# Layer 0 edge groups and block finishing: the last full group of chunks becomes two half groups, with the last two blocks instead of three finished after the loop

A Trainium2 kernel in raw Bass, reviewed for correctness before it was run.

## The reference

~~~python
import numpy as np
import jax
import jax.numpy as jnp
def _softmax(x, axis=-1):
    return jax.nn.softmax(x, axis=axis)
def _gelu(x):
    return jax.nn.gelu(x, approximate=True)
def _silu(x):
    return jax.nn.silu(x)
def _sigmoid(x):
    return jax.nn.sigmoid(x)
def _layernorm(x, axis=-1, eps=1e-05):
    m = jnp.mean(x, axis=axis, keepdims=True)
    v = jnp.var(x, axis=axis, keepdims=True)
    return (x - m) / jnp.sqrt(v + eps)
def _scatter_add(tgt, idx, src, axis=0):
    return tgt.at[idx].add(src)
def _segment_sum(src, seg, n):
    return jax.ops.segment_sum(src, seg, n)
kernel_name = 'mk_gnn_preln_d2_gnn_r8_1e8d78'
def setup_inputs(seed: int=0):
    np.random.seed(seed)
    _w = jnp.asarray
    def _rec_inputs():
        import jax
        import jax.numpy as jnp
        _gk = jax.random.key(seed)
        x = -0.0001126 + 1 * jax.random.normal(jax.random.fold_in(_gk, 1), (3750, 256), jnp.float32)
        src = jax.random.randint(jax.random.fold_in(_gk, 2), (120000,), 0, 3750, jnp.int32)
        dst = jnp.minimum((3750 * jax.random.uniform(jax.random.fold_in(_gk, 3), (120000,)) ** 2.0).astype(jnp.int32), 29999)
        _o = jnp.argsort(dst, stable=True)
        src = src[_o]
        dst = dst[_o]
        edge_type_8 = jax.random.randint(jax.random.fold_in(_gk, 12), (120000,), 0, 8, jnp.int32)
        return (x, src, dst, edge_type_8)
    x, src, dst, edge_type_8 = _rec_inputs()
    def _L0_gnn_setup():
        import jax, jax.numpy as jnp
        import numpy as np
        N_NODES = 3750
        N_EDGES = 60000
        IN_FEAT = 256
        OUT_FEAT = 256
        N_RELS = 8
        N_HEADS = 4
        HEAD_DIM = OUT_FEAT // N_HEADS
        LEAKY_SLOPE = 0.2
        key = jax.random.key(seed)
        ks = jax.random.split(key, 8)
        inputs = jax.random.normal(ks[0], (N_NODES, IN_FEAT), dtype=jnp.float32)
        conv_weights = jax.random.normal(ks[1], (N_RELS, N_HEADS, IN_FEAT, HEAD_DIM), dtype=jnp.float32) * (1.0 / np.sqrt(IN_FEAT))
        attn_l = jax.random.normal(ks[2], (N_RELS, N_HEADS, HEAD_DIM), dtype=jnp.float32) * 0.1
        attn_r = jax.random.normal(ks[3], (N_RELS, N_HEADS, HEAD_DIM), dtype=jnp.float32) * 0.1
        h_bias = jax.random.normal(ks[4], (OUT_FEAT,), dtype=jnp.float32) * 0.02
        edge_src = jax.random.randint(ks[5], (N_EDGES,), 0, N_NODES, dtype=jnp.int32)
        edge_dst = jax.random.randint(ks[6], (N_EDGES,), 0, N_NODES, dtype=jnp.int32)
        edge_type = jax.random.randint(ks[7], (N_EDGES,), 0, N_RELS, dtype=jnp.int32)
        return {'inputs': inputs, 'conv_weights': conv_weights, 'attn_l': attn_l, 'attn_r': attn_r, 'h_bias': h_bias, 'edge_src': edge_src, 'edge_dst': edge_dst, 'edge_type': edge_type}
    _L0_gnn_all = _L0_gnn_setup()
    _L0_gnn_in = {k: v for k, v in _L0_gnn_all.items() if k in ('conv_weights', 'attn_l', 'attn_r', 'h_bias')}
    del _L0_gnn_all
    def _L1_gnn_setup():
        import jax, jax.numpy as jnp
        import numpy as np
        N_NODES = 2500
        N_EDGES = 80000
        D = 256
        N_RELS = 8
        N_BASES = 4
        LN_EPS = 1e-05
        key = jax.random.key(seed)
        ks = jax.random.split(key, 8)
        node_feats = jax.random.normal(ks[0], (N_NODES, D), dtype=jnp.float32)
        src = jax.random.randint(ks[1], (N_EDGES,), 0, N_NODES, dtype=jnp.int32)
        dst = jax.random.randint(ks[2], (N_EDGES,), 0, N_NODES, dtype=jnp.int32)
        edge_types = jax.random.randint(ks[3], (N_EDGES,), 0, N_RELS, dtype=jnp.int32)
        basis = jax.random.normal(ks[4], (N_BASES, D, D), dtype=jnp.float32) * (1.0 / np.sqrt(D))
        comp = jax.random.normal(ks[5], (N_RELS, N_BASES), dtype=jnp.float32) * (1.0 / np.sqrt(N_BASES))
        loop_w = jax.random.normal(ks[6], (D, D), dtype=jnp.float32) * (1.0 / np.sqrt(D))
        h_bias = jnp.zeros((D,), dtype=jnp.float32)
        ln_gamma = jnp.ones((D,), dtype=jnp.float32)
        ln_beta = jnp.zeros((D,), dtype=jnp.float32)
        return {'node_feats': node_feats, 'src': src, 'dst': dst, 'edge_types': edge_types, 'basis': basis, 'comp': comp, 'loop_w': loop_w, 'h_bias': h_bias, 'ln_gamma': ln_gamma, 'ln_beta': ln_beta}
    _L1_gnn_all = _L1_gnn_setup()
    _L1_gnn_in = {k: v for k, v in _L1_gnn_all.items() if k in ('basis', 'comp', 'loop_w', 'h_bias', 'ln_gamma', 'ln_beta')}
    del _L1_gnn_all
    return {'x': x, 'src': src, 'dst': dst, 'edge_type_8': edge_type_8, 'L0_gnn_conv_weights': _L0_gnn_in['conv_weights'], 'L0_gnn_attn_l': _L0_gnn_in['attn_l'], 'L0_gnn_attn_r': _L0_gnn_in['attn_r'], 'L0_gnn_h_bias': _L0_gnn_in['h_bias'], 'L1_gnn_basis': _L1_gnn_in['basis'], 'L1_gnn_comp': _L1_gnn_in['comp'], 'L1_gnn_loop_w': _L1_gnn_in['loop_w'], 'L1_gnn_h_bias': _L1_gnn_in['h_bias'], 'L1_gnn_ln_gamma': _L1_gnn_in['ln_gamma'], 'L1_gnn_ln_beta': _L1_gnn_in['ln_beta']}
def reference(x, src, dst, edge_type_8, L0_gnn_conv_weights, L0_gnn_attn_l, L0_gnn_attn_r, L0_gnn_h_bias, L1_gnn_basis, L1_gnn_comp, L1_gnn_loop_w, L1_gnn_h_bias, L1_gnn_ln_gamma, L1_gnn_ln_beta):
    import jax
    import jax.numpy as jnp
    def _L0_gnn_ref(inputs, conv_weights, attn_l, attn_r, h_bias, edge_src, edge_dst, edge_type):
        import jax, jax.numpy as jnp
        import numpy as np
        N_NODES = 3750
        N_EDGES = 60000
        IN_FEAT = 256
        OUT_FEAT = 256
        N_RELS = 8
        N_HEADS = 4
        HEAD_DIM = OUT_FEAT // N_HEADS
        LEAKY_SLOPE = 0.2
        feat_all = jnp.einsum('ni,rhid->rnhd', inputs, conv_weights)
        feat_src_e = feat_all[edge_type, edge_src]
        feat_dst_e = feat_all[edge_type, edge_dst]
        el = jnp.sum(feat_src_e * attn_l[edge_type], axis=-1)
        er = jnp.sum(feat_dst_e * attn_r[edge_type], axis=-1)
        e = jax.nn.leaky_relu(el + er, negative_slope=LEAKY_SLOPE)
        m = jax.ops.segment_max(e, edge_dst, num_segments=N_NODES)
        ex = jnp.exp(e - m[edge_dst])
        denom = jax.ops.segment_sum(ex, edge_dst, num_segments=N_NODES)
        alpha = ex / denom[edge_dst]
        h = jax.ops.segment_sum(alpha[..., None] * feat_src_e, edge_dst, num_segments=N_NODES)
        h = h.reshape(N_NODES, OUT_FEAT) + h_bias
        return h
    def _L1_gnn_ref(node_feats, src, dst, edge_types, basis, comp, loop_w, h_bias, ln_gamma, ln_beta):
        import jax, jax.numpy as jnp
        import numpy as np
        N_NODES = 2500
        N_EDGES = 80000
        D = 256
        N_RELS = 8
        N_BASES = 4
        LN_EPS = 1e-05
        W = jnp.einsum('rb,bio->rio', comp, basis)
        h_all = jnp.einsum('ni,rio->nro', node_feats, W)
        msgs = h_all[src, edge_types]
        agg = jax.ops.segment_sum(msgs, dst, num_segments=node_feats.shape[0])
        rgcn_out = agg + node_feats @ loop_w + h_bias
        h = jax.nn.gelu(rgcn_out + node_feats, approximate=False)
        mu = jnp.mean(h, axis=-1, keepdims=True)
        var = jnp.mean(jnp.square(h - mu), axis=-1, keepdims=True)
        return (h - mu) * jax.lax.rsqrt(var + LN_EPS) * ln_gamma + ln_beta
    h = jnp.maximum(_layernorm(x, axis=-1), 0.0)
    x = x + _L0_gnn_ref(h, L0_gnn_conv_weights, L0_gnn_attn_l, L0_gnn_attn_r, L0_gnn_h_bias, src, dst, edge_type_8)
    h = jnp.maximum(_layernorm(x, axis=-1), 0.0)
    x = x + _L1_gnn_ref(h, src, dst, edge_type_8, L1_gnn_basis, L1_gnn_comp, L1_gnn_loop_w, L1_gnn_h_bias, L1_gnn_ln_gamma, L1_gnn_ln_beta)
    return x
_drawn_inputs = setup_inputs
def setup_inputs(seed=0):
    import zlib
    import numpy as np
    out = dict(_drawn_inputs(seed))
    spreads = {'L1_gnn_h_bias': (0.0, 0.455), 'L1_gnn_ln_gamma': (1.0, 0.2), 'L1_gnn_ln_beta': (0.0, 0.1)}
    factors = {'L0_gnn_h_bias': 2.68}
    for name, (base, spread) in spreads.items():
        noise = np.random.default_rng([zlib.crc32(name.encode()), seed]).standard_normal(out[name].shape)
        drawn = base * np.exp(spread * noise) if base else spread * noise
        out[name] = jnp.asarray(drawn.astype(out[name].dtype))
    for name, factor in factors.items():
        out[name] = (out[name] * factor).astype(out[name].dtype)
    return out
~~~

## The kernel before

This version passed the check below.

Parts that the change does not touch are left out, as marked.

~~~python
from contextlib import ExitStack
import concourse.bass as bass
import numpy as np
from concourse import mybir
N, E, D, NREL, NH, HD = 3750, 120000, 256, 8, 4, 64
NB = 30
TAIL = N - (NB - 1) * 128
PAIRS = (E + NB * 255) // 256
CH = 2 * PAIRS
G = 32
KT = -(-CH // 128)
PAD = KT * 128 - CH
GROUPS = [(PAD, G - PAD)] + [(k, G) for k in range(G, KT * 128, G)]
SLOTS = E // 128 + NB
TWOS = (SLOTS - NB) // 2 * 2
END1 = G + TWOS
GROUPS1 = [(k, min(G, END1 - k)) for k in range(0, END1, G)]
UNITS = [(k, 1) for k in range(G - (SLOTS - TWOS), G)] + [(k, 2) for k in range(G, END1, 2)]
ENT = 2 * NB + 3
ENDS = [(3 * i, 3 * i + 3, 3 * i + 4, 3 * i + 5, 3 * i + 6) for i in range(8)] + [
    (24, 26, 27, 28, 29), (26, 27, 29, 29, None), (27, NB, 30, None, None)]
ER, EC = 125, 960
PARTS = (slice(0, 112), slice(112, ER))
EP = E + 128
ROW0 = D + NH
WIDE = NREL * (ROW0 + NH)
CW = 424
FAR = 1048576.0
NEG = -1e30
CUT = 1e31
BIG = float(2.0**100)
F32, I32, BF16, FR = mybir.dt.float32, mybir.dt.int32, mybir.dt.bfloat16, mybir.dt.float32r
UPPER = -4096
ND = 5
CUTS = 15
SIGNS = 21
TURN = 25
EASED = 15
ALU = mybir.AluOpType
ACT = mybir.ActivationFunctionType
AX = mybir.AxisListType.X
VE, SE, SYE = mybir.EngineType.DVE, mybir.EngineType.Activation, mybir.EngineType.SP
def program(nc, x, src, dst, et, w0, al, ar, hb0, basis, comp, loopw, hb1, gam, bet, out):
    tab0 = nc.dram_tensor("tab0", [NB * 128 * NREL, ROW0], F32).ap()
    tab1 = nc.dram_tensor("tab1", [NB * 128 * NREL, D], F32).ap()
    w1d = nc.dram_tensor("w1d", [128, 2, 2048], F32).ap()
    xn = nc.dram_tensor("xn", [NB, 128, D], F32).ap()
    tab1p = tab1.rearrange("(q r) f -> q (r f)", r=NREL)
    sdst = nc.dram_tensor("sdst", [EP, 1], F32).ap()
    skey = nc.dram_tensor("skey", [EP, 1], F32).ap()
    okey = nc.dram_tensor("okey", [E], F32).ap()
    place = nc.dram_tensor("place", [N, 1], F32).ap()
    dlt = nc.dram_tensor("dlt", [KT * 128, 128], BF16).ap()
    typ = nc.dram_tensor("typ", [KT * 128, 128], BF16).ap()
    qd = nc.dram_tensor("qd", [KT * 128, 127], F32).ap()
    maskd = nc.dram_tensor("maskd", [6, KT, 4, 4, G], F32).ap()
    rtot = nc.dram_tensor("rtot", [ER], F32).ap()
    ctx = ExitStack()
    with ctx:
        def sb(name, shape, dt=F32):
            return ctx.enter_context(nc.sbuf_tensor(name, shape, dt))
        def sem(name):
            return ctx.enter_context(nc.semaphore(name))
        def over(name, shape, dt, at):
            return nc.alloc_sbuf_tensor_at(name, shape, dt, offset=at)[tuple(slice(None) for _ in shape)]
        X = sb("X", [128, NB, D])
        acc_at = nc.sbuf_base
        x_at = acc_at - 4 * NB * D
        ACC = sb("ACC", [128, NB * ROW0])
        z_at = nc.sbuf_base
        Z = sb("Z", [128, 2 * G * ROW0])
        FE = Z.rearrange("p (s k f) -> p s k f", s=2, f=ROW0)
        STF = Z[:, 0:2 * NREL * ROW0].rearrange("p (s n) -> p s n", s=2)
        ST = Z[:, 0:2 * NREL * ROW0].rearrange("p (s r f) -> p s r f", s=2, f=ROW0)
        z0 = 2 * NREL * ROW0
        W0 = Z[:, z0:z0 + 4096].rearrange("p (c n) -> p c n", c=2)
        BAS = Z[:, z0 + 4096:z0 + 6144].rearrange("p (c b o) -> p c b o", c=2, b=4)
        PRD = Z[:, z0 + 6144:z0 + 8192]
        oh_at = nc.sbuf_base
        OHZ = sb("OHZ", [128, 2 * G * 128])
        OH = OHZ.rearrange("p (s k d) -> p s k d", s=2, d=128)
        ERB = ACC[:, 6656:6656 + NB * 32]
        DLB = OHZ[:, G * 128:].bitcast(BF16).rearrange("p (s k e) -> p s k e", s=2, e=128)
        ALR = (OHZ[:, 4800:6848], Z[:, z0 + 4096:z0 + 6144])
        DN, SN, TN, KN, JN = (OHZ[0:ER, EC * i:EC * (i + 1)] for i in range(5))
        TK = OHZ[:, 4800:5824].rearrange("p (t e) -> p t e", e=128)
        TL = OHZ[:, 5824:6848].rearrange("p (t e) -> p t e", e=128)
        H = OHZ[:, 6848:7360].rearrange("p (s f) -> p s f", s=2)
        MR = OHZ[0:48, 7360:7872].rearrange("p (g h k) -> p g h k", g=4, h=4)
# ... lines 90 to 92 left out
        DL = sb("DL", [128, KT * 128], BF16)
        KI = sb("KI", [128, KT * 128], I32)
        td_at = nc.sbuf_base
        TD = sb("TD", [128, KT, 128])
        TY = TD[:, :, :].rearrange("p t e -> p (t e)").bitcast(BF16).rearrange("p (s c) -> p s c", s=2)
        iob = sb("iob", [128, 128])
        IDX = sb("IDX", [128, 130])
# ... lines 100 to 108 left out
        WH = over("wh0", [128, 2, WIDE], FR, acc_at)
        WX = over("wx0", [128, 2, WIDE], FR, z_at + 4 * z0 + 32768)
        HX = over("hx0", [128, 2, 2, 256], FR, acc_at + 8 * WIDE)
        W1 = over("w1", [128, 2, 2048], F32, x_at)
        ST1 = over("st1", [128, 4, 512], F32, x_at + 16384)
        XB = over("xb", [128, 2, D], F32, x_at + 24576)
        HT = over("ht", [128, 2, 128], F32, x_at + 26624)
        LWS = over("lws", [128, 2, D], F32, x_at + 27648)
        HB0 = over("hb0s", [128, D], F32, x_at + 29696)
        HB1 = over("hb1s", [1, D], F32, wex_at)
        HXA = over("hxa", [128, 2, ND, 256], FR, dl_at)
        ELB = sb("ELB", [128, ND, 32])
        MT = ACC[:, 5632:7680]
# ... lines 122 to 153 left out
        ERM = sb("ERM", [128, 1024])
        TLB = ERM[:, 0:512].bitcast(BF16).rearrange("p (t e) -> p t e", e=128)
        TYB = ERM[:, 512:1024].bitcast(BF16).rearrange("p (t e) -> p t e", e=128)
        ERG = sb("ERG", [128, G // 2, 96], BF16)
        TI = OHZ[:, 1920:2944].bitcast(I32).rearrange("p (t e) -> p t e", e=128)
# ... lines 159 to 165 left out
        TDF = TD[:, :, :].rearrange("p t e -> p (t e)")
# ... lines 167 to 170 left out
        EV = sb("EV", [128, G * 4])
        E2 = sb("E2", [128, G * 4])
        QQ = sb("QQ", [128, 129])
        FBW = sb("FBW", [128, 2, 128])
        FW, BW = FBW[:, 0, :], FBW[:, 1, :]
        MXZ = sb("MXZ", [128, 2, 128])
        MX, ZR = MXZ[:, 0, :], MXZ[:, 1, :]
        EX = sb("EX", [128, 128])
        HTL = HT, FBW, MXZ
        PK = sb("PK", [128, 2])
        RV = sb("RV", [1, 2, 128])
        MK = sb("MK", [1, 6, 128])
        MA = sb("MA", [128, 6, KT])
        MB = sb("MB", [128, 4, KT])
        MC = sb("MC", [128, 2, KT])
        sf = sb("sf", [1, 128])
        tb = sb("tb", [1, 128])
        CF = sb("CF", [1, 2, 128])
        CC = sb("CC", [128, 2])
# ... lines 190 to 201 left out
        PB = [ctx.enter_context(nc.psum_tensor(f"PB{i}", [128, 512], F32)) for i in range(8)]
# ... lines 203 to 205 left out
        def sort_if_needed(e):
# ... lines 207 to 225 left out
            def piece(i, second):
# ... lines 227 to 249 left out
                if second:
                    link(e.tensor_tensor(pos, cnt, rank, ALU.add))
                    link(e.tensor_copy(qn[:, 1:2], pos))
                    at = bass.IndirectOffsetOnAxis(ap=qn[:, 1:2], axis=0)
                    e.indirect_dma_start(sdst, at, dcf, None).then_inc(q_p[second], 16)
                    e.indirect_dma_start(skey, at, key, None).then_inc(q_p[second], 16)
                    hold(q_p[second], (i + 1) * 32)
                hold(q_s[second], (i + 1) * 16)
# ... lines 258 to 297 left out
        s_m, s_w1p, s_er, s_dp, s_nx, s_mt, s_mr = (sem(f"s_{n}") for n in ("m", "w1p", "er", "dp", "nx", "mt", "mr"))
        s_sc, s_ty, s_es, s_oh, s_pick, s_eg = (sem(f"s_{n}") for n in ("sc", "ty", "es", "oh", "pick", "eg"))
        s_e2, s_et, s_pk, s_row, s_cf, s_cc = (sem(f"s_{n}") for n in ("e2", "et", "pk", "row", "cf", "cc"))
        s_z, s_fx, s_mx, s_zr, s_xr, s_wt, s_fm1, s_ff, s_ef = (
# ... lines 302 to 326 left out
        d_fe = [[sem(f"d_fe{i}{j}") for j in range(4)] for i in range(2)]
        d_wj = sem("d_wj")
        d_out = sem("d_out")
        d_rows = sem("d_rows")
        NG = len(GROUPS)
        full = (NB - 1) * 128
        XS = ((0, 2), (2, 6), (6, 14), (14, 22), (22, NB - 1))
        NORMS = [(0, 2), (2, 3), (3, 6)] + [(a, a + 3) for a in range(6, NB, 3)]
        NPAIR = CH // 2
        NUNIT = len(UNITS)
        FIN = len(NORMS) + 1
        VISITS = KT // 2
        def x_of(k):
            return next((i for i, (a, b) in enumerate(XS) if k < b), len(XS))
        def norm_of(b):
            return next(i for i, (a, c) in enumerate(NORMS) if b < c) + 1
        def hx_of(b, i):
            return HXA[:, i, b, :] if b < ND else HX[:, i, b % 2, :]
        def product_no(b, j):
            if b < ND:
                return 4 * b + j + 1 if j < 4 else 4 * ND + b + 1
            return 5 * b + j + 1
        def reuses_hx(b):
            return b >= ND + 2
        def pair_no(g, q):
            return (GROUPS[g][0] - PAD) // 2 + q
        def units_before(k):
            return sum(a < k for a, n in UNITS)
# ... lines 355 to 357 left out
        def quarters(g):
            return -(-GROUPS[g][1] // 8)
        def batch_no(g, c):
            return sum(quarters(i) for i in range(g)) + c // 8
        def halves(g):
            return 2 if GROUPS[g][1] > 4 else 1
        def scored(g, half):
            return sum(halves(i) for i in range(g)) + half + 1
        def all_scored(g):
            return scored(g, halves(g) - 1)
        def mask_loads(g):
            return 1 if GROUPS[g][1] == G else 4
        def added_in_turn(g):
            return 0 if GROUPS[g][1] <= 8 else 9 if g == NG - 1 else 4
        def cuts(g):
            return 5, 8, 11
        def early(g):
            return 6 if 0 < g < NG - 2 else 4
        def landed(layer, g, k):
            if layer == 0:
                return d_fe[g % 2][0], sum(16 * GROUPS[i][1] for i in range(g % 2, g + 1, 2))
            before = sum(16 * GROUPS[i][1] for i in range(g % 2, NG, 2)) if k == 0 else 0
            return d_fe[g % 2][k], before + sum(16 * (part(i, c) == k) for i in range(g % 2, g + 1, 2) for c in range(GROUPS1[i][1])
                                               if not absent(GROUPS1[i][0] + c))
        def part(g, c):
            return c // 4 if g == len(GROUPS1) - 1 else c // 8
        def absent(k):
            return k < UNITS[0][0]
        def rows0(g):
            return FE[:, g % 2, 0:GROUPS[g][1], :]
        def rows1(g, k):
            return FE[:, g % 2, k, 0:D]
        def added_by(g):
            return NPAIR + units_before(GROUPS1[g][0] + GROUPS1[g][1])
        def finished_in(g):
            return g - 4
        def product_of(r, j):
            return 5 * NB + (5 * r if r < finished_in(NG - 1) else 4 * r + finished_in(NG - 1)) + j + 1
        def own_product(r):
            return product_of(r, 4) if r < finished_in(NG - 1) else product_of(NB, 0) + r - finished_in(NG - 1)
        def moved(r, j):
            return 3 * NB + 4 * r + j + 1
        LATE = finished_in(NG - 1)
        def flip_bank(r):
            return PB[4 if r >= LATE else 1]
        def quarter_bank(r, j):
            return PB[2 + j % 2 if r >= LATE else (0, 6, 7, 1)[j]]
        def own_bank(r):
            return PB[2 + r - LATE if r >= LATE else 0]
        def flipped(r):
            return HTL[max(r - LATE, 0)]
        def block_rows(e, engine, r, t):
            if r == NB - 1:
                return t[full:full + min(128, t.shape[0] - full)]
            at = nc.values_load_multi_w_load_instructions(
                nbi[0:1, r:r + 1], engines=[engine], min_val=0, max_val=(NB - 2) * 128, skip_runtime_bounds_check_because=
                "the table of ranks holds the numbers of blocks 0 to NB - 2, times 128")[1]
            return t[bass.ds(at[0], 128)]
        class Order:
            def __init__(self, own):
# ... lines 418 to 446 left out
        def _(sp):
# ... lines 448 to 553 left out
            load_types(1)
            def load_block(r):
                if r > 1:
                    sp.wait_ge(s_h, NB + r - 1)
                    sp.wait_ge(d_xn[r % 2], 16 * (r // 2))
                t = block_rows(sp, SYE, r, x)
                sp.dma_start(XB[0:t.shape[0], r % 2, :], t).then_inc(d_xb[r % 2], 16)
            def store_block(r):
                sp.wait_ge(s_xn, r + 1)
                sp.dma_start(xn[r], XB[:, r % 2, :]).then_inc(d_xn[r % 2], 16)
            def store_table(r):
                t = block_rows(sp, SYE, r, tab1p)
                for j in range(4):
# ... lines 567 to 579 left out
            sp.wait_ge(s_prm, 1)
            load_block(0)
            load_block(1)
            for g in range(NG):
                if g + 1 < NG:
# ... lines 585 to 588 left out
                if g + 2 < NG:
                    sp.wait_ge(s_sc, all_scored(g))
                    load_targets(g + 2)
                    sp.wait_ge(s_ty, all_scored(g))
                    load_types(g + 2)
                r = finished_in(g)
                if 0 <= r < LATE:
                    store_block(r)
                    load_block(r + 2)
                    store_table(r)
            sp.wait_ge(s_fx, NG)
            for i, t in ((2, gam), (3, bet)):
                sp.dma_start(rows[:, i, :], t.rearrange("(o n) -> o n", o=1).to_broadcast([128, D])).then_inc(d_rows, 16)
            store_block(LATE)
            load_block(LATE + 2)
            store_block(LATE + 1)
            store_table(LATE)
            store_block(LATE + 2)
            store_table(LATE + 1)
            store_table(LATE + 2)
            for i in range(2):
                sp.wait_ge(d_xn[i], 16 * NB // 2)
            for j in range(4):
                sp.wait_ge(d_st[j], 16 * NB)
            sp.wait_ge(s_own, NB)
            for b in range(0, NB, 5):
                sp.dma_start(X[:, b:b + 5, :], xn[b:b + 5].rearrange("b p f -> p b f")).then_inc(d_back, 16)
            for b in range(NB):
                t = block_rows(sp, SYE, b, out)
                sp.wait_ge(s_pl, b + 1)
                sp.dma_start(t, X[0:t.shape[0], b, :]).then_inc(d_out, 16)
            sp.wait_ge(d_out, NB * 16)
        @block.gpsimd
        def _(pool):
# ... lines 623 to 635 left out
            pool.iota(key16[:, :], [[32, 4], [1, 4]], base=0, channel_multiplier=0,
                      allow_small_or_imprecise_dtypes=True).then_inc(*o.of())
            pool.iota(kid[:, :], [[128, KT]], base=0, channel_multiplier=1,
                      allow_small_or_imprecise_dtypes=True).then_inc(*o.of())
            pool.wait_ge(*o.last())
            pool.affine_select(out=ident[:, :], in_=ident[:, :], compare_op=ALU.not_equal, fill=1.0,
                               base=0, pattern=[[-1, 128]], channel_multiplier=1).then_inc(*o.of(s_const))
            pool.affine_select(out=MX[:, :], in_=MX[:, :], compare_op=ALU.not_equal, fill=1.0,
                               base=-127, pattern=[[-1, 128]], channel_multiplier=1).then_inc(*o.of())
            pool.affine_select(out=ZR[:, :], in_=ZR[:, :], compare_op=ALU.not_equal, fill=1.0,
                               base=127, pattern=[[-1, 128]], channel_multiplier=1).then_inc(*o.of(s_const))
            for j in range(4):
# ... lines 648 to 681 left out
            for t in range(KT):
                at = bass.IndirectOffsetOnAxis(ap=offi[:, t:t + 1], axis=0)
                pool.indirect_dma_start(TD[:, t, :], None, sdst, at).then_inc(d_off, 16)
                pool.indirect_dma_start(TK[:, t, :], None, skey, at).then_inc(d_off, 16)
            pool.wait_ge(d_off, 16 * 2 * KT)
            relation_weights(1, range(7, NREL))
            def fetch(layer, g, tab, width):
                k0, n = (GROUPS, GROUPS1)[layer][g]
                for k in range(n):
# ... lines 691 to 707 left out
                    to = FE[:, g % 2, k, 0:width] if layer else rows0(g)[:, k, :]
                    pool.indirect_dma_start(to, None, tab, at).then_inc(d_fe[g % 2][part(g, k) * layer], 16)
            pool.wait_ge(s_mm, 5 * NB)
            pool.wait_ge(s_ev, 3 * NB)
# ... lines 712 to 719 left out
            for t in range(KT):
                at = bass.IndirectOffsetOnAxis(ap=offi1[:, t:t + 1], axis=0)
                pool.indirect_dma_start(TD[:, t, :], None, sdst, at).then_inc(d_off, 16)
                pool.indirect_dma_start(ERM[:, 128 * t:128 * t + 128], None, skey, at).then_inc(d_off, 16)
            pool.wait_ge(d_off, 16 * 4 * KT)
            pool.tensor_tensor(TD[:, :, :], TD[:, :, :], lo1[:, :].unsqueeze(2).to_broadcast([128, KT, 128]),
# ... lines 726 to 732 left out
        def _(dv):
# ... lines 734 to 737 left out
            dv.tensor_copy(idb[:, :], ident[:, :]).then_inc(*o.of())
            dv.tensor_copy(pid[:, 0:1], kid[:, 0:1]).then_inc(*o.of())
            dv.wait_ge(*o.last())
            dv.tensor_scalar(pid[:, 1:2], pid[:, 0:1], 28, 2, ALU.bitwise_and, ALU.logical_shift_right).then_inc(*o.of())
# ... lines 742 to 924 left out
            def edge_counts():
# ... lines 926 to 928 left out
                dv.memset(MK[0:1, 0, 0:1], -1.0).then_inc(*o.of(s_minus))
                i = MA[:, 0, :].bitcast(I32)
                dv.wait_ge(*o.last())
                dv.tensor_copy(i, kid[:, :]).then_inc(*o.of())
                dv.wait_ge(*o.last())
                dv.tensor_scalar(i, i, G - 1, None, ALU.bitwise_and).then_inc(*o.of())
                dv.wait_ge(*o.last())
                dv.tensor_copy(MA[:, 1, :], i).then_inc(*o.of())
                dv.wait_ge(*o.last())
                dv.tensor_scalar(MC[:, 0, :], MA[:, 1, :], 0.0, None, ALU.is_gt).then_inc(*o.of())
                dv.wait_ge(*o.last(2))
                dv.tensor_scalar(MC[:, 1, :], MA[:, 1, :], G - 1.0, None, ALU.is_lt).then_inc(*o.of())
                dv.wait_ge(*o.last(2))
                dv.tensor_scalar(inc[:, :], io30[:, :], 128.0, -0.5, ALU.mult, ALU.add).then_inc(*o.of(s_key))
                yield
                for i in range(4):
                    dv.wait_ge(d_e[i], 16 if i == 2 else 32)
                dv.wait_ge(*o.last(2))
                dv.scalar_tensor_tensor(KN, SN.bitcast(I32), 8.0, TN.bitcast(I32), ALU.mult, ALU.add).then_inc(*o.of(s_key))
                dv.wait_ge(*o.last(2))
                dv.tensor_copy(JN, DN.bitcast(I32)).then_inc(*o.of(s_key))
                dv.wait_ge(*o.last(2))
                dv.tensor_scalar(SN[0:1, 0:128], iob[0:1, :], 233.0, None, ALU.mult).then_inc(*o.of(s_pad))
                dv.wait_ge(*o.last(2))
                dv.memset(SN[0:1, 128:256], FAR).then_inc(*o.of(s_pad))
# ... lines 954 to 972 left out
                dv.wait_ge(*o.last())
                dv.memset(stt[:, NB:NB + 1], float(E)).then_inc(*o.of())
                dv.tensor_reduce(vio[:, :], PB[5][0:1, 286:288], AX, ALU.add).then_inc(*o.of())
                dv.wait_ge(*o.last())
# ... lines 977 to 986 left out
                dv.wait_ge(*o.last())
                dv.tensor_tensor_scan(inc[:, :], nch[:, :], zer[:, :], float(PAD), ALU.add, ALU.add).then_inc(*o.of())
                dv.wait_ge(*o.last())
                dv.tensor_tensor(bse[:, :], inc[:, :], nch[:, :], ALU.subtract).then_inc(*o.of())
# ... lines 991 to 1010 left out
                dv.wait_ge(*o.last())
                dv.scalar_tensor_tensor(off[:, :], kid[:, :], 128.0, off[:, :], ALU.mult, ALU.add).then_inc(*o.of())
                dv.wait_ge(*o.last())
                dv.tensor_scalar(lo[:, :], kid[:, :], float(PAD), FAR, ALU.is_lt, ALU.mult).then_inc(*o.of())
                dv.wait_ge(*o.last())
                dv.tensor_tensor(off[:, :], off[:, :], lo[:, :], ALU.add).then_inc(*o.of())
                dv.wait_ge(*o.last())
                dv.tensor_scalar(off[:, :], off[:, :], float(E), None, ALU.min).then_inc(*o.of())
                dv.wait_ge(*o.last())
                dv.tensor_copy(offi[:, :], off[:, :]).then_inc(*o.of(s_off))
# ... lines 1021 to 1024 left out
                dv.wait_ge(*o.last())
                dv.tensor_scalar(bkc[:, :], bk[:, :], float(NB - 1), None, ALU.min).then_inc(*o.of(s_bkc))
                yield
                dv.wait_ge(s_bt, 1)
                dv.tensor_copy(bkt[:, :], PB[5][0:KT, 256:384]).then_inc(*o.of())
                dv.wait_ge(*o.last())
                dv.tensor_scalar(b260[:, :], bkt[:, 0:128:2], float(ROW0), None, ALU.mult).then_inc(*o.of())
                dv.wait_ge(*o.last())
                dv.tensor_scalar(b32[:, :], PB[5][0:KT, 384:512:2], 32.0, None, ALU.mult).then_inc(*o.of(s_blk))
                yield from units_first()
            def masks():
# ... lines 1036 to 1054 left out
                dv.wait_ge(*o.last())
                dv.tensor_tensor(ga, gr, MC[:, 0, :], ALU.mult).then_inc(*o.of())
                dv.wait_ge(s_nx, 1)
                dv.wait_ge(*o.last())
                dv.tensor_tensor(gb, dl, cn, ALU.mult).then_inc(*o.of())
                dv.wait_ge(*o.last())
                dv.tensor_tensor(gb, gb, MC[:, 1, :], ALU.mult).then_inc(*o.of())
                dv.wait_ge(*o.last())
                dv.tensor_scalar(MA[:, 0:2, :], MA[:, 0:2, :], 1.0, CUT, ALU.subtract, ALU.mult).then_inc(*o.of())
# ... lines 1064 to 1172 left out
            def onehot0(g, c):
# ... lines 1174 to 1177 left out
                dv.tensor_tensor(OH[:, 0, c:c + w, :], DL[:, k0 + c:k0 + c + w].unsqueeze(2).to_broadcast([128, w, 128]),
                                 (iob[:, :] if c and g == NG - 1 else lanes).unsqueeze(1).to_broadcast([128, w, 128]), ALU.is_equal).then_inc(*o.of(s_oh))
            def scale_rows(g, c):
                s, n = g % 2, GROUPS[g][1]
# ... lines 1182 to 1187 left out
            def attend(g):
# ... lines 1189 to 1220 left out
                L, B = RV[:, 0, 0:R], RV[:, 1, 0:R]
# ... lines 1222 to 1314 left out
            for g in range(NG):
                k0, n = GROUPS[g]
                q0 = pair_no(g, 0)
                begun, before = (added_in_turn(g - 1), GROUPS[g - 1][1] // 2) if g else (0, 0)
                steps = attend(g)
                next(steps)
                next(steps)
                cut = cuts(g)
                for q in range(begun, min(cut[0], before)):
                    add(q0 - before + q, ROW0, 0)
                next(steps)
                for q in range(cut[0], min(cut[1], before)):
                    add(q0 - before + q, ROW0, 0)
                next(steps)
                for q in range(cut[1], min(cut[2], before)):
                    add(q0 - before + q, ROW0, 0)
                next(steps, None)
                scale_rows(g, 0)
                for q in range(cut[2], before):
                    add(q0 - before + q, ROW0, 0)
                if g:
                    rescale(g)
                norm = finish(finished_in(g)) if finished_in(g) >= 0 else iter(())
                if g + 1 < NG:
                    next(norm, None)
                for c in range(8, n, 8):
                    if g == NG - 1:
                        onehot0(g, c)
                    scale_rows(g, c)
                    if c == 8 or g == NG - 1:
                        for q in range(3 * (c // 8 - 1), 3 * (c // 8)):
                            add(q0 + q, ROW0, 0)
                    elif c == 16:
                        add(q0 + 3, ROW0, 0)
                    if c == 8 and g + 1 < NG:
                        next(norm, None)
                if g + 1 < NG:
                    types(g + 1)
                if g + 1 < NG:
                    for c in range(8, n, 8):
                        onehot0(g, c)
                    onehot0(g + 1, 0)
                    load_places(g + 1)
            next(norm, None)
            for q in range(added_in_turn(NG - 1), GROUPS[NG - 1][1] // 2):
                add(pair_no(NG - 1, q), ROW0, 0)
                if q == added_in_turn(NG - 1):
                    next(norm, None)
            for r in range(LATE + 1, NB):
                for _ in finish(r):
                    pass
            for i in range(2):
                dv.wait_ge(s_pt, VISITS + i + 1)
                dv.tensor_copy(KI[:, 512 * i:512 * i + 512], PB[6 + i][:, :]).then_inc(*o.of(s_ki))
            def onehot(g):
                k0, n = GROUPS1[g]
                if g >= 2:
                    dv.wait_ge(s_pair, NPAIR + units_before(k0 - G))
                dv.tensor_tensor(OH[:, g % 2, 0:n, :], DL[:, k0:k0 + n].unsqueeze(2).to_broadcast([128, n, 128]),
                                 lanes.unsqueeze(1).to_broadcast([128, n, 128]), ALU.is_equal).then_inc(*o.of(s_o1))
            dv.wait_ge(d_rows, 2 * 16)
# ... lines 1376 to 1426 left out
        def _(ac):
# ... lines 1428 to 1505 left out
            def turned(g):
                d = DLB[:, g % 2, 0:GROUPS[g][1], :].rearrange("p k e -> p (k e)")
                ac.wait_ge(d_dlb[g % 2], 16 * (g // 2 + 1))
                ac.activation(d, d, ACT.Abs, bias=kid[:, 0:1], scale=-1.0).then_inc(*o.of())
                ac.wait_ge(*o.last())
                ac.activation(d, d, ACT.Relu, bias=ones[:, 0:1], scale=-1.0).then_inc(*o.of())
# ... lines 1512 to 1522 left out
            def move_quarter(r, j):
                ac.wait_ge(s_mm, product_of(r, j))
                if r:
                    ac.wait_ge(d_st[j], 16 * r)
                ac.activation(ST1[:, j, :], quarter_bank(r, j)[:, :], ACT.Copy).then_inc(*o.of(s_ev))
            def move_own(r):
                ac.wait_ge(s_mm, own_product(r))
                ac.activation(ACC[:, ROW0 * r:ROW0 * r + D], own_bank(r)[:, 0:D], ACT.Copy).then_inc(*o.of(s_own))
            def normed(r):
                root(r, r + 1, FIN + r)
                ac.wait_ge(s_nm, FIN + r)
                if r:
                    ac.wait_ge(s_tr, NB + r)
                ac.activation(H0[:, 1, :], XB[:, r % 2, :], ACT.Relu, bias=nmr[:, r:r + 1], scale=rs[:, r:r + 1]).then_inc(*o.of(s_h))
            def move_flipped(r):
                ac.wait_ge(s_tr, NB + r + 1)
                ac.activation(flipped(r)[:, :, :].rearrange("p c n -> p (c n)"), flip_bank(r)[:, 0:256], ACT.Copy).then_inc(*o.of(s_ht))
# ... lines 1540 to 1549 left out
            for g in range(NG):
                k0, n = GROUPS[g]
                R = 4 * n
                if g + 1 < NG:
                    turned(g + 1)
                r = finished_in(g - 1)
                if r >= 0:
                    for j in range(4):
                        move_quarter(r, j)
                    move_own(r)
                if g + 1 < NG:
                    stage(g + 1)
                ac.wait_ge(s_z, g + 1)
                ac.activation(fe, fz, ACT.Exp).then_inc(*o.of(s_fx))
                ac.wait_ge(s_zr, g + 1)
                ac.activation(EX[0:R, :], ZR[0:R, :], ACT.Exp).then_inc(*o.of(s_xr))
                r = finished_in(g)
                if r >= 0:
                    normed(r)
                    move_flipped(r)
            for r in range(LATE, NB):
                move_quarter(r, 0)
                if r + 1 < NB:
                    normed(r + 1)
                move_quarter(r, 1)
                move_quarter(r, 2)
                if r + 1 < NB:
                    move_flipped(r + 1)
                move_quarter(r, 3)
            ac.wait_ge(s_oh, batch_no(NG - 1, G))
            for i in range(2):
                ac.wait_ge(s_pt, VISITS + i + 3)
                ac.activation(DL[:, 512 * i:512 * i + 512], PB[i][:, :], ACT.Copy).then_inc(*o.of(s_kt))
            for r in range(LATE, NB):
                move_own(r)
            ac.activation(dn4[:, 0, 0:1], ones[:, 0:1], ACT.Gelu).then_inc(*o.of())
            for i, (first, end, ready, at, then) in enumerate(ENDS):
                ac.wait_ge(s_add, added_by(ready))
                for r in range(first, end):
                    t = ACC[:, ROW0 * r:ROW0 * r + D]
                    ac.activation(t, t, ACT.Gelu).then_inc(*o.of(s_ge))
                root(first, end, FIN + NB + i)
        @block.tensor
        def _(pe):
# ... lines 1594 to 1600 left out
            def product(upper, lower, to, parts):
                for i, hx in enumerate((upper, lower)):
                    for c in range(2):
                        for u in range(2 - i):
                            last = pe.matmul(to, hx[:, 128 * c:128 * c + 128], parts[u](c),
                                             start=(i == 0 and c == 0 and u == 0), stop=(i == 1 and c == 1))
                last.then_inc(s_mm, 1)
            def columns(b, j):
                if b == 0:
                    pe.wait_ge(s_wh, 2 * j + 2)
                    pe.wait_ge(s_wx, 2 * j + 2)
                if b == ND and j == 0:
                    pe.wait_ge(s_wh, 11)
                    pe.wait_ge(s_wx, 11)
                if j == 0:
                    pe.wait_ge(s_hi, b + 1)
                    pe.wait_ge(s_lo, b + 1)
                if b and j == 0:
                    pe.wait_ge(s_e0, b)
                elif j == 4:
# ... lines 1621 to 1707 left out
            def select(g):
# ... lines 1709 to 1717 left out
                last.then_inc(s_es, 1)
            def late(g, a, b):
                for q in range(a, min(b, GROUPS[g][1] // 2)) if g >= 0 else ():
                    if q % 4 == 0:
                        pe.wait_ge(s_oh if q else s_sr, batch_no(g, 2 * q) + 1)
                        if q and g == NG - 1:
                            pe.wait_ge(s_sr, batch_no(g, 2 * q) + 1)
                    weigh(g, 2 * q, 2, ROW0, 0)
            def flip_block(r):
# ... lines 1727 to 1731 left out
                pe.transpose(to[:, 128:256], H0[:, 1, 128:256], ident[:, :]).then_inc(s_tr, 1)
            def block_products(r):
                pe.wait_ge(s_ht, r + 1)
                if r == 0:
# ... lines 1736 to 1749 left out
            def own_product_of(r):
                h, to = flipped(r), own_bank(r)
                pe.wait_ge(s_ev, moved(r, 0) if r < LATE else moved(NB - 1, 3))
                pe.matmul(to[:, 0:D], ones[0:1, :], HB1[:, :], start=True, stop=False)
                for c in range(2):
# ... lines 1755 to 1780 left out
            for g in range(NG):
                k0, n = GROUPS[g]
                R = 4 * n
                pe.wait_ge(s_e2, g + 1)
                pe.transpose(PB[4][0:R, 0:128], E2[:, 0:R], ident[:, :]).then_inc(s_et, 1)
                late(g - 1, early(g - 1), 8)
                pe.wait_ge(s_pk, g + 1)
                pe.transpose(PB[5][0:1, 0:R], PK[0:R, 0:1], ident[0:R, 0:R])
                pe.transpose(PB[5][0:1, 128:128 + R], PK[0:R, 1:2], ident[0:R, 0:R]).then_inc(s_row, 1)
                late(g - 1, 8, 9)
                pe.wait_ge(s_cf, g + 1)
                pe.matmul(PB[4][0:R, 256:257], CF[:, 0, 0:R], ones[0:1, 0:1], start=True, stop=True)
                pe.matmul(PB[4][0:R, 257:258], CF[:, 1, 0:R], ones[0:1, 0:1], start=True, stop=True).then_inc(s_cc, 1)
                late(g - 1, 9, 13)
                pe.wait_ge(s_xr, g + 1)
                pe.transpose(PB[5][:, 256:256 + R], EX[0:R, :], ident[0:R, 0:R]).then_inc(s_wt, 1)
                if g:
                    pe.wait_ge(s_fm1, g)
                    pe.matmul(PB[4][:, 400:404], OH[0:1, 0, 0, :], fm, start=True, stop=True).then_inc(s_ff, 1)
                late(g - 1, 13, 16)
                if g + 1 < NG:
                    scores(g + 1, 0)
                late(g, 0, 3)
                if g + 1 < NG and halves(g + 1) > 1:
                    scores(g + 1, 1)
                late(g, 3, 4)
                r = finished_in(g)
                if 0 <= r < LATE:
                    flip_block(r)
                    block_products(r)
                if g + 1 < NG:
                    select(g + 1)
                if 0 <= r < LATE:
                    own_product_of(r)
                    pe.wait_ge(s_own, r + 1)
                if g + 1 < NG:
                    late(g, 4, early(g))
            late(NG - 1, 4, 14)
            flip_block(LATE)
            late(NG - 1, 14, 16)
            block_products(LATE)
            block_products(LATE + 1)
            block_products(LATE + 2)
            pe.wait_ge(s_loc, 4)
            pe.wait_ge(s_add, NPAIR)
            turn_back(lambda t: ERM[:, 128 * t:128 * t + 128], (PB[6], PB[7]))
            turn_back(lambda t: TD[:, t, :], (PB[0], PB[1]))
            for r in range(LATE, NB):
                own_product_of(r)
            pe.wait_ge(s_ki, 2)
            pe.wait_ge(s_kt, VISITS + 2)
            pe.wait_ge(s_own, NB)
            for g in range(len(GROUPS1)):
                pe.wait_ge(s_o1, g + 1)
                for u in units_of(g):
# ... lines 1836 to 1839 left out
_INS = ['x', 'src', 'dst', 'edge_type_8', 'L0_gnn_conv_weights', 'L0_gnn_attn_l', 'L0_gnn_attn_r', 'L0_gnn_h_bias',
        'L1_gnn_basis', 'L1_gnn_comp', 'L1_gnn_loop_w', 'L1_gnn_h_bias', 'L1_gnn_ln_gamma', 'L1_gnn_ln_beta']
def kernel(**inputs):
# ... lines 1843 to 1846 left out
    for name in _INS:
# ... lines 1848 to 1852 left out
        args.append(nc.dram_tensor(f"in_{name}", a.shape, mybir.dt.from_np(a.dtype), kind="ExternalInput").ap())
    o = nc.dram_tensor("out_0", (N, D), F32, kind="ExternalOutput").ap()
# ... lines 1855 to 1858 left out
~~~

## The change

The last 32-chunk group of the attention layer is split into two groups of 16. The work that trails the final group becomes shorter, and block 27 can be finished inside the loop like its predecessors. Only blocks 28 and 29 then go through the late path with its separate PSUM banks. The chain masks get an extra cut at chunk 1008, and the add, weigh, store and evacuation schedules are re-derived from a fixed `LATE = NB - 2`.

~~~diff
--- before.py
+++ after.py
@@ -9,9 +9,10 @@
 CH = 2 * PAIRS
 G = 32
 KT = -(-CH // 128)
 PAD = KT * 128 - CH
-GROUPS = [(PAD, G - PAD)] + [(k, G) for k in range(G, KT * 128, G)]
+CUT0 = KT * 128 - G // 2
+GROUPS = [(PAD, G - PAD)] + [(k, G) for k in range(G, KT * 128 - G, G)] + [(CUT0 - G // 2, G // 2), (CUT0, G // 2)]
 SLOTS = E // 128 + NB
 TWOS = (SLOTS - NB) // 2 * 2
 END1 = G + TWOS
 GROUPS1 = [(k, min(G, END1 - k)) for k in range(0, END1, G)]
@@ -335,8 +336,9 @@
         NPAIR = CH // 2
         NUNIT = len(UNITS)
         FIN = len(NORMS) + 1
         VISITS = KT // 2
+        LATE = NB - 2
         def x_of(k):
             return next((i for i, (a, b) in enumerate(XS) if k < b), len(XS))
         def norm_of(b):
             return next(i for i, (a, c) in enumerate(NORMS) if b < c) + 1
@@ -367,9 +369,9 @@
             return scored(g, halves(g) - 1)
         def mask_loads(g):
             return 1 if GROUPS[g][1] == G else 4
         def added_in_turn(g):
-            return 0 if GROUPS[g][1] <= 8 else 9 if g == NG - 1 else 4
+            return 0 if GROUPS[g][1] <= 8 else 3 if g == NG - 1 else 4
         def cuts(g):
             return 5, 8, 11
         def early(g):
             return 6 if 0 < g < NG - 2 else 4
@@ -389,16 +391,15 @@
             return FE[:, g % 2, k, 0:D]
         def added_by(g):
             return NPAIR + units_before(GROUPS1[g][0] + GROUPS1[g][1])
         def finished_in(g):
-            return g - 4
+            return g - 4 if g < LATE + 4 else -1
         def product_of(r, j):
-            return 5 * NB + (5 * r if r < finished_in(NG - 1) else 4 * r + finished_in(NG - 1)) + j + 1
+            return 5 * NB + (5 * r if r < LATE else 4 * r + LATE) + j + 1
         def own_product(r):
-            return product_of(r, 4) if r < finished_in(NG - 1) else product_of(NB, 0) + r - finished_in(NG - 1)
+            return product_of(r, 4) if r < LATE else product_of(NB, 0) + r - LATE
         def moved(r, j):
             return 3 * NB + 4 * r + j + 1
-        LATE = finished_in(NG - 1)
         def flip_bank(r):
             return PB[4 if r >= LATE else 1]
         def quarter_bank(r, j):
             return PB[2 + j % 2 if r >= LATE else (0, 6, 7, 1)[j]]
@@ -599,14 +600,11 @@
             sp.wait_ge(s_fx, NG)
             for i, t in ((2, gam), (3, bet)):
                 sp.dma_start(rows[:, i, :], t.rearrange("(o n) -> o n", o=1).to_broadcast([128, D])).then_inc(d_rows, 16)
             store_block(LATE)
-            load_block(LATE + 2)
             store_block(LATE + 1)
             store_table(LATE)
-            store_block(LATE + 2)
             store_table(LATE + 1)
-            store_table(LATE + 2)
             for i in range(2):
                 sp.wait_ge(d_xn[i], 16 * NB // 2)
             for j in range(4):
                 sp.wait_ge(d_st[j], 16 * NB)
@@ -937,8 +935,11 @@
                 dv.wait_ge(*o.last())
                 dv.tensor_scalar(MC[:, 0, :], MA[:, 1, :], 0.0, None, ALU.is_gt).then_inc(*o.of())
                 dv.wait_ge(*o.last(2))
                 dv.tensor_scalar(MC[:, 1, :], MA[:, 1, :], G - 1.0, None, ALU.is_lt).then_inc(*o.of())
+                for i, at in ((0, CUT0), (1, CUT0 - 1)):
+                    dv.wait_ge(*o.last(2))
+                    dv.scalar_tensor_tensor(MC[:, i, :], kid[:, :], float(at), MC[:, i, :], ALU.not_equal, ALU.mult).then_inc(*o.of())
                 dv.wait_ge(*o.last(2))
                 dv.tensor_scalar(inc[:, :], io30[:, :], 128.0, -0.5, ALU.mult, ALU.add).then_inc(*o.of(s_key))
                 yield
                 for i in range(4):
@@ -1334,10 +1335,9 @@
                     add(q0 - before + q, ROW0, 0)
                 if g:
                     rescale(g)
                 norm = finish(finished_in(g)) if finished_in(g) >= 0 else iter(())
-                if g + 1 < NG:
-                    next(norm, None)
+                next(norm, None)
                 for c in range(8, n, 8):
                     if g == NG - 1:
                         onehot0(g, c)
                     scale_rows(g, c)
@@ -1345,23 +1345,22 @@
                         for q in range(3 * (c // 8 - 1), 3 * (c // 8)):
                             add(q0 + q, ROW0, 0)
                     elif c == 16:
                         add(q0 + 3, ROW0, 0)
-                    if c == 8 and g + 1 < NG:
+                    if c == 8:
                         next(norm, None)
+                if n == G // 2 and g + 1 < NG:
+                    add(q0 + 3, ROW0, 0)
                 if g + 1 < NG:
                     types(g + 1)
                 if g + 1 < NG:
                     for c in range(8, n, 8):
                         onehot0(g, c)
                     onehot0(g + 1, 0)
                     load_places(g + 1)
-            next(norm, None)
             for q in range(added_in_turn(NG - 1), GROUPS[NG - 1][1] // 2):
                 add(pair_no(NG - 1, q), ROW0, 0)
-                if q == added_in_turn(NG - 1):
-                    next(norm, None)
-            for r in range(LATE + 1, NB):
+            for r in range(LATE, NB):
                 for _ in finish(r):
                     pass
             for i in range(2):
                 dv.wait_ge(s_pt, VISITS + i + 1)
@@ -1566,8 +1565,10 @@
                 r = finished_in(g)
                 if r >= 0:
                     normed(r)
                     move_flipped(r)
+            normed(LATE)
+            move_flipped(LATE)
             for r in range(LATE, NB):
                 move_quarter(r, 0)
                 if r + 1 < NB:
                     normed(r + 1)
@@ -1575,9 +1576,9 @@
                 move_quarter(r, 2)
                 if r + 1 < NB:
                     move_flipped(r + 1)
                 move_quarter(r, 3)
-            ac.wait_ge(s_oh, batch_no(NG - 1, G))
+            ac.wait_ge(s_oh, batch_no(NG - 1, G // 2))
             for i in range(2):
                 ac.wait_ge(s_pt, VISITS + i + 3)
                 ac.activation(DL[:, 512 * i:512 * i + 512], PB[i][:, :], ACT.Copy).then_inc(*o.of(s_kt))
             for r in range(LATE, NB):
@@ -1814,14 +1815,12 @@
                     own_product_of(r)
                     pe.wait_ge(s_own, r + 1)
                 if g + 1 < NG:
                     late(g, 4, early(g))
-            late(NG - 1, 4, 14)
+            late(NG - 1, 4, 16)
             flip_block(LATE)
-            late(NG - 1, 14, 16)
             block_products(LATE)
             block_products(LATE + 1)
-            block_products(LATE + 2)
             pe.wait_ge(s_loc, 4)
             pe.wait_ge(s_add, NPAIR)
             turn_back(lambda t: ERM[:, 128 * t:128 * t + 128], (PB[6], PB[7]))
             turn_back(lambda t: TD[:, t, :], (PB[0], PB[1]))
~~~

## The check

The check is the build for the chip, then a run in the instruction-level simulator with its race detector on. The run must end, and the outputs must be finite and agree with the reference within bounds. The ways it can end:

A. it passes
B. a data race: two accesses to the same memory (SBUF, PSUM or DRAM) that nothing orders, a PSUM bank conflict among them
C. a semaphore race: a wait that different increments can meet, or an increment or clear that is not ordered with a wait and can change what the wait sees
D. deadlock or hang: instructions wait on each other for ever, whether the build finds the cycle, the simulator stops, or the run times out
E. NaN or inf turns up in an output or on the way
F. wrong values: finite, but they differ from the reference by more than the check allows
G. a read of memory that was never written or still holds another tile's data, or an access out of bounds
H. the build refuses the kernel: no space, an operand or instruction that the hardware rules do not allow, or a check of the builder such as low-precision accumulation
I. the chip stops the program with an error

## The review, before the run

**Numbers.** PAIRS = 498, CH = 996, KT = 8, PAD = 28, CUT0 = 1008. GROUPS is now (28,4), thirty groups of 32 starting at 32 to 960, (992,16) and (1008,16). NG goes from 32 to 33. Pairs are 2 + 480 + 8 + 8 = 498 = NPAIR. `finished_in` gives 0..27 for g = 4..31 and -1 for g = 32. LATE is 28.

**Pair schedule.**
- At g = 31 DVE adds q 0..2 at c = 8 and q 3 in the new `if n == G // 2` line, so `added_in_turn` = 4 holds.
- At g = 32 it adds 31's q 4, then 5..7. The later ranges are empty (8..8 and 11..8).
- Group 32 adds 0..2 in the loop and 3..7 after it.
- PE weighs 31: 0..3 in trip 31, then `late(31, 4, 8)` in trip 32, since `early(31)` = 4. It weighs 32: 0..3 in the loop and 4..7 in `late(NG - 1, 4, 16)`.
- No pair is missed or done twice.
- PE needs `s_e2` before weighing 31's q 4, and DVE signals that first, as in the old final trip. No cycle was found.

**OH reuse.** `onehot0(32, 0)` overwrites chunks 0..7 after `add(q0 + 3)`, so pairs 0..3 of group 31 have been read. `onehot0(32, 8)` comes after all of group 31 has been added. `s_oh` and `s_sr` total 1 + 120 + 2 + 2 = 125. ACT's wait `batch_no(NG - 1, G // 2)` is 125, so DL is not overwritten early.

**Mask cut.** With last(2) meaning the second-to-last operation, the first new `scalar_tensor_tensor` waits for the MC[:,0] write and the second for the MC[:,1] write. That matches the existing SN overwrite, which is guarded the same way. `kid` holds the chunk number exactly in fp32. MC[:,0] is cleared at 1008 and MC[:,1] at 1007. The boundaries at 992 and 1023 already follow from `& (G - 1)`.

**Block 27 as a regular block.**
- PE trip 31 flips it into PB[1], uses PB[0], 6, 7, 1, and waits `s_own` ≥ 28.
- ACT evacuates it at the head of trip 32, through `finished_in(g - 1)` = 27.
- `turn_back` later writes banks 6, 7, 0, 1, behind that wait.
- Both `next(norm)` calls run at g = 31 because c = 8 exists there.
- Its edges must lie in the first 482 pairs. Ranks ascending in size is inferred; the skewed data then leaves block 28 a large tail, so this holds comfortably.

**Late blocks 28 and 29.**
- `product_of(28, 0)` = 150 + 140 + 1, which follows 28 × 5 products. The own products come after all 148 others.
- PB[2] and PB[3] carry quarters only after DVE's final adds, because `finish(28)` now follows them. Own products wait for `moved(NB - 1, 3)`.
- PB[4] for the flip follows `rescale(32)` through `s_nm` and `s_h`.
- HT for 28 is free after `own_product_of(27)`. FBW for 29 is free after the last attention step.

**SP.** `load_block` covers 0, 1 and 2..29, the last at g = 31 after `store_block(27)`. Stores total 15 per `d_xn` and 30 per `d_st`. `store_table(28)` comes after `store_block(29)`; ACT runs `normed(29)` before `move_quarter(29, 0)`, so there is no loop.

**Parity.** NG is now odd, so slot 0 of FE is the last one used in layer 0. `landed(1, ...)` sums `range(g % 2, NG, 2)` and adapts. Layer 1 gathers need all of tab1, whose last stores follow every layer 0 weigh on PE.

**Numerics.** Group 32 probably holds only padding (about 484 real pairs are expected). DL is far out of range there, so the one-hot rows are zero and the carried rescale should have no effect. Its scores stay finite.

**Least trust.** The unseen bodies of the mask load, `scores`, `types`, `select`, `stage` and `load_places` now meet n = 16, and a group starting at offset 16 within its 32. The likeliest slip is a mask slice taken from the end of the 32, which would misread group 31. `mask_loads` gives 4 for any n other than 32, and `halves` tests n > 4. Group 0 already exercises a partial group, so general code is likely.

A 0.71, B 0.06, C 0.02, D 0.09, E 0.01, F 0.07, G 0.02, H 0.02, I 0.00

Forecast: A

## The result

The version passed the check. It also gave the right result on a Trainium2 chip.

## An earlier try

An earlier version of this change deadlocked:

~~~text
DeadlockException: Deadlock detected!
simulate(): machine quiescent with 45 timeline(s) still parked — deadlock:
  core 0 I-17245: parked on SemWait { wait: SyncWait { sync_type: semaphore, id: 154, ant_name: Some("s_es"), wait_mode: sem_ge_imm, wait_value: Some(33), wait_reg: None }, receive_overhead_ns: 7 }
  core 0 I-17247: parked on DeviceAcquire { device: Engine { engine: DVE, component: WAIT_STAGE }, role: OTHER, parts: DeviceParts { mask: 65535, mode: 0 } }
  core 0 I-17249: parked on DeviceAcquire { device: Engine { engine: DVE, component: WAIT_STAGE }, role: OTHER, parts: DeviceParts { mask: 65535, mode: 0 } }
  core 0 I-17251: parked on DeviceAcquire { device: Engine { engine: DVE, component: WAIT_STAGE }, role: OTHER, parts: DeviceParts { mask: 65535, mode: 0 } }
  core 0 I-17253: parked on DeviceAcquire { device: Engine { engine: DVE, component: WAIT_STAGE }, role: OTHER, parts: DeviceParts { mask: 65535, mode: 0 } }
  core 0 I-17255: parked on DeviceAcquire { device: Engine { engine: DVE, component: WAIT_STAGE }, role: OTHER, parts: DeviceParts { mask: 65535, mode: 0 } }
[cut]
~~~

From that version to this one:

~~~diff
--- before.py
+++ after.py
@@ -1342,18 +1342,20 @@
                         onehot0(g, c)
                     scale_rows(g, c)
                     if c == 8 or g == NG - 1:
                         for q in range(3 * (c // 8 - 1), 3 * (c // 8)):
                             add(q0 + q, ROW0, 0)
                     elif c == 16:
                         add(q0 + 3, ROW0, 0)
                     if c == 8:
                         next(norm, None)
+                if n == G // 2 and g + 1 < NG:
+                    add(q0 + 3, ROW0, 0)
                 if g + 1 < NG:
                     types(g + 1)
                 if g + 1 < NG:
                     for c in range(8, n, 8):
                         onehot0(g, c)
                     onehot0(g + 1, 0)
                     load_places(g + 1)
             for q in range(added_in_turn(NG - 1), GROUPS[NG - 1][1] // 2):
                 add(pair_no(NG - 1, q), ROW0, 0)
@@ -1569,19 +1571,19 @@
             for r in range(LATE, NB):
                 move_quarter(r, 0)
                 if r + 1 < NB:
                     normed(r + 1)
                 move_quarter(r, 1)
                 move_quarter(r, 2)
                 if r + 1 < NB:
                     move_flipped(r + 1)
                 move_quarter(r, 3)
-            ac.wait_ge(s_oh, batch_no(NG - 1, G))
+            ac.wait_ge(s_oh, batch_no(NG - 1, G // 2))
             for i in range(2):
                 ac.wait_ge(s_pt, VISITS + i + 3)
                 ac.activation(DL[:, 512 * i:512 * i + 512], PB[i][:, :], ACT.Copy).then_inc(*o.of(s_kt))
             for r in range(LATE, NB):
                 move_own(r)
             ac.activation(dn4[:, 0, 0:1], ones[:, 0:1], ACT.Gelu).then_inc(*o.of())
             for i, (first, end, ready, at, then) in enumerate(ENDS):
                 ac.wait_ge(s_add, added_by(ready))
                 for r in range(first, end):
~~~

## Which parts matter

Each of these was run through the same check:

- the change without its part at lines 603 to 941 (from `load_block(LATE + 2)`) of the kernel before: was refused by the build ("IndexError: slice (Some(30), Some(31), None) for dimension 1 is out of range [0, 30] for [128, 30] /   line 447, in program: @block.sync /   line 604, in _: load_block(LATE + 2)")
- the change without its part at lines 1579 to 1823 (from `ac.wait_ge(s_oh, batch_no(NG - 1, G))`) of the kernel before: deadlocked ("DeadlockException: Deadlock detected! / simulate(): machine quiescent with 7 timeline(s) still parked — deadlock: /   core 0 I-1668: parked on SemWait { wait: SyncWait { sync_type: semaphore, id: 207, ant_name: Some("s_own"), wait_mode: sem_ge_imm, wait_value: Some(30), wait_reg: None }, receive_overhead_ns: 0 }")

## Why

**The skipped pair.** NG is 33. `added_in_turn(31)` returns 4, so in trip 32 DVE starts group 31's leftovers at q = 4. Trip 31 must therefore add q 0..3. The c = 8 branch gives q 0..2, because `3 * (c // 8 - 1)` is 0. The `elif c == 16` line that adds q 3 for a full group never fires when n is 16. The new line `if n == G // 2 and g + 1 < NG:` supplies it.

The earlier try lacked that line and deadlocked, with an instruction parked on `s_es` at 33. Other parked instructions queue for the DVE wait stage, which suggests DVE as the waiter.
- **Holder.** `select` ends in `last.then_inc(s_es, 1)`. One call per group makes the 33rd increment `select(32)`. PE issues it in trip 31, after `late(g, 3, 4)`, `flip_block(27)` and `block_products(27)`.
- **Waiter.** On that reading, DVE ran on with q 3 unadded and waited for that select, while PE stood at or before it.
- **Not printed.** The PE wait itself is left out or cut. A wait for the bank or count that the missing add would have released fits best, but this is inference.

Even past that point, one missing add would leave `pe.wait_ge(s_add, NPAIR)` a count short, taking one increment per `add`.

**ACT's count.** `s_oh` rises once per `onehot0`, 1 + 120 + 2 + 2 = 125 times. The new wait `batch_no(NG - 1, G // 2)` is 123 + 2 = 125. The old `batch_no(NG - 1, G)` is 127, which can never come. The earlier try also held that wait, but ACT reaches it only after its loop, later than the reported stall.

**The tail without its part.** The run that kept the old lines from ACT's wait through PE's tail parked on `s_own` at 30. That value needs `move_own(29)`, which stands after ACT's `s_oh` wait in ACT's code. Two waits are each enough to stop it:
- ACT at 127 of 125.
- PE in `block_products(LATE + 2)`, which is block 30 and needs `s_ht` at 31, while ACT moves 30 flipped blocks.

The run does not separate the two. The old `late(NG - 1, 4, 14)` and `late(NG - 1, 14, 16)` are harmless, since the range is clamped to 8 pairs.

**SP.** `load_block(LATE + 2)` would be block 30. The build refused it at the slice of `nbi`, as the first left-out run shows. With LATE = 28, blocks 0 to 29 are loaded and stored once each, and the final waits of 16 × 15 on `d_xn` and 16 × 30 on `d_st` match.

**Late blocks.** `finished_in(32)` is -1, so block 28 needs `normed(LATE)` and `move_flipped(LATE)` after ACT's loop. PE weighs group 32's q 4..7 before `flip_block(LATE)`. DVE adds them before `finish(28)`, so neither waits on the other's later work. Putting the flip before a remaining weigh would close a cycle (not run).

**Product numbers.** `product_of(NB, 0)` is 299, that is 150 + 28 × 5 + 2 × 4 + 1, so own products are numbered after the rest.

**Mask cut.** `kid` is 128 t + p, the chunk number. Chunk 1008 would pass `> 0` with value 16 and 1007 would pass `< 31` with 15, so both need the explicit `not_equal`. The run that left this out stopped in the build on SP's line, so the mask's effect was not run. By estimate about 484 of 498 pairs hold edges, so group 32 (pairs 490 on) may be all padding. The passing check is then weak evidence for the cut.

**Also unsettled.** Block 27 is finished in trip 31, so its edges must end before pair 482. That holds if ranks ascend by size. No run on another graph is shown.

## On a chip

The version gave the right result on a Trainium2 chip, so the schedule held there for this input. The Trainium skill's "PSUM — Partial Sum Buffer" page says the hardware does not arbitrate accesses that collide in a bank and quadrant, and that wrong data can appear near the edge of an overlap window without an error, so one good run does not prove every bank handover at other timings. Nothing shown covers other inputs.

## The review in hindsight

The forecast was right, and the deciding step was the pair and batch count with real numbers. The review wrote that "q 3 in the new `if n == G // 2` line, so `added_in_turn` = 4 holds", and that "ACT's wait `batch_no(NG - 1, G // 2)` is 125". These are exactly the two places that the earlier try lacked. The count of 148 products ahead of the two late own products and the bank order for blocks 28 and 29 also agree with the printed code.

The least trust went to unseen helper bodies meeting n = 16, which was reasonable, since they could not be read. The shown runs broke elsewhere, at hand-kept counts and block ranges in printed lines: the extra add, ACT's batch wait or PE's block 30, and SP's block 30. The review checked the pair count, ACT's wait and SP's blocks, but did not say what a slip there leads to: a hang for the counts, a refused build for SP's block 30.

On the mask cut it worked out the wait order, on its stated reading of `last(2)`, and the values. It noted that group 32 is probably padding under "Numerics", but did not conclude that a wrong cut could pass the check unseen.

## What to carry to other kernels

When a loop's last group is split or resized, recount every constant derived from the old size on every engine: which items each trip handles, where the next trip resumes, and each final wait against its total of increments. A branch keyed to an offset, such as `elif c == 16`, silently vanishes for a group too short to reach that offset. Here the earlier try that skipped one add deadlocked, and keeping the old final wait and tail deadlocked too. When reading a run with a part left out, check whether an earlier refusal hid the rest of that part.
